# A change to a kernel

A Trainium2 kernel in Tile. Each change is traced through the code before it is run; then its result is given, and at the end why.

## The inputs

From the reference program:

~~~python
kernel_name = 'mk_xattn_seq_d4_seqx_r4_3a6ed1'
~~~

The reference program's inputs, by name, type and shape:

~~~text
x: float32 [4, 1024, 288]
ctx_1152: float32 [4, 64, 288]
mask_BxSxS2_ff0: float32 [4, 1024, 64]
L0_xattn_ln1_g: float32 [288]
L0_xattn_ln1_b: float32 [288]
L0_xattn_wq1: float32 [288, 288]
L0_xattn_bq1: float32 [288]
L0_xattn_wk1: float32 [288, 288]
L0_xattn_bk1: float32 [288]
L0_xattn_wv1: float32 [288, 288]
L0_xattn_bv1: float32 [288]
L0_xattn_wo1: float32 [288, 288]
L0_xattn_bo1: float32 [288]
L0_xattn_ln2_g: float32 [288]
L0_xattn_ln2_b: float32 [288]
L0_xattn_wq2: float32 [288, 288]
L0_xattn_bq2: float32 [288]
L0_xattn_wk2: float32 [288, 288]
L0_xattn_bk2: float32 [288]
L0_xattn_wv2: float32 [288, 288]
L0_xattn_bv2: float32 [288]
L0_xattn_wo2: float32 [288, 288]
L0_xattn_bo2: float32 [288]
L0_xattn_ln3_g: float32 [288]
L0_xattn_ln3_b: float32 [288]
L0_xattn_wfc1: float32 [1152, 288]
L0_xattn_bfc1: float32 [1152]
L0_xattn_wfc2: float32 [288, 1152]
L0_xattn_bfc2: float32 [288]
L1_xattn_Wq: float32 [288, 288]
L1_xattn_Wk: float32 [288, 288]
L1_xattn_Wv: float32 [288, 288]
L1_xattn_Wo: float32 [288, 288]
L1_xattn_Wk_vip: float32 [288, 288]
L1_xattn_Wv_vip: float32 [288, 288]
L1_xattn_Wo_vip: float32 [288, 288]
L2_xattn_ln1_g: float32 [288]
L2_xattn_ln1_b: float32 [288]
L2_xattn_Wq1: float32 [288, 288]
L2_xattn_Wk1: float32 [288, 288]
L2_xattn_Wv1: float32 [288, 288]
L2_xattn_Wo1: float32 [288, 288]
L2_xattn_bo1: float32 [288]
L2_xattn_ln2_g: float32 [288]
L2_xattn_ln2_b: float32 [288]
L2_xattn_Wq2: float32 [288, 288]
L2_xattn_Wk2: float32 [288, 288]
L2_xattn_Wv2: float32 [288, 288]
L2_xattn_Wo2: float32 [288, 288]
L2_xattn_bo2: float32 [288]
L2_xattn_ln3_g: float32 [288]
L2_xattn_ln3_b: float32 [288]
L2_xattn_Wff1: float32 [288, 2304]
L2_xattn_bff1: float32 [2304]
L2_xattn_Wff2: float32 [1152, 288]
L2_xattn_bff2: float32 [288]
L3_xattn_ln1_g: float32 [288]
L3_xattn_ln1_b: float32 [288]
L3_xattn_wq1: float32 [288, 288]
L3_xattn_bq1: float32 [288]
L3_xattn_wk1: float32 [288, 288]
L3_xattn_bk1: float32 [288]
L3_xattn_wv1: float32 [288, 288]
L3_xattn_bv1: float32 [288]
L3_xattn_wo1: float32 [288, 288]
L3_xattn_bo1: float32 [288]
L3_xattn_ln2_g: float32 [288]
L3_xattn_ln2_b: float32 [288]
L3_xattn_wq2: float32 [288, 288]
L3_xattn_bq2: float32 [288]
L3_xattn_wk2: float32 [288, 288]
L3_xattn_bk2: float32 [288]
L3_xattn_wv2: float32 [288, 288]
L3_xattn_bv2: float32 [288]
L3_xattn_wo2: float32 [288, 288]
L3_xattn_bo2: float32 [288]
L3_xattn_ln3_g: float32 [288]
L3_xattn_ln3_b: float32 [288]
L3_xattn_wfc1: float32 [1152, 288]
L3_xattn_bfc1: float32 [1152]
L3_xattn_wfc2: float32 [288, 1152]
L3_xattn_bfc2: float32 [288]
~~~

## The kernel

This version passes the check below. Parts that the changes do not touch are left out, as marked.

~~~python
import math
from contextlib import ExitStack, contextmanager
import concourse.bass as bass
import concourse.tile as tile
from concourse import mybir, bass_isa
from concourse.masks import make_identity
from concourse._compat import with_exitstack
F32 = mybir.dt.float32
BF16 = mybir.dt.bfloat16
I32 = mybir.dt.int32
AF = mybir.ActivationFunctionType
ALU = mybir.AluOpType
AX = mybir.AxisListType
PSUM = bass.MemoryType.PSUM
P = 128
B, S, C, H, D, T, FF = 4, 1024, 288, 16, 18, 64, 1152
NTB = S // P
NT = B * NTB
CK, NC3 = 96, 3
HP = 32
NG = 4
N_VIP = T - 4
MAGIC = 12582912.0
SCALE = 1.0 / math.sqrt(D)
class Net:
# ... lines 26 to 29 left out
        self.wk = None
        self.sm = ctx.enter_context(tc.tile_pool(name="small", bufs=4))
        self.idf = self.cp.tile([P, P], F32, name="idf")
# ... lines 33 to 46 left out
    def work(self, name, bufs=2):
        outer = self.wk
        with self.tc.tile_pool(name=name, bufs=bufs) as self.wk:
            yield
        self.wk = outer
    def ps2(self):
        return self.pa.tile([P, 2, 512], F32, tag="A", name="ps2")
    def ps1(self, dt=F32):
        return self.pb.tile([P, 512 if dt == F32 else 1024], dt, tag="B", name="ps1")
    def tmp(self, n, tag, dt=F32):
        return self.wk.tile([P, n], dt, tag=tag, name=tag)
    def stat(self, shape, tag):
        return self.sm.tile(shape, F32, tag=tag, name=tag)
# ... lines 60 to 69 left out
        st = self.stat([P, NTB, 6], "st")
# ... lines 71 to 78 left out
        nc.scalar.activation(y, y, AF.Exp, scale=-0.5)
# ... lines 80 to 112 left out
        kc = n // width
        am = self.stat([P, 1], "am")
        nc.vector.tensor_reduce(am, h, AX.X, ALU.max, apply_absolute_value=True)
        sc = self.stat([P, 1], "sc")
        nc.vector.tensor_scalar(sc, am, 1.0 / 127.0, 1e-8, ALU.mult, ALU.add)
        rs = self.stat([P, 1], "rs")
# ... lines 119 to 123 left out
        qT = self.wk.tile([width, kc, P], BF16, tag=f"qT{n}", name="qT")
# ... lines 125 to 140 left out
            "T": pool.tile([width, n_in // width, n_out + 1], BF16, name=f"{name}T"),
# ... lines 142 to 150 left out
        oc = n_out // CK
        width, kc, _ = w["T"].shape
# ... lines 153 to 159 left out
        sw = self.sm.tile([CK, oc], F32, tag="wsw", name="wsw")
# ... lines 161 to 169 left out
            t = self.wk.tile([CK, n_in], F32, tag=f"wt{n_in}", name="wt")
# ... lines 171 to 193 left out
                    col = self.wk.tile([CK, P], F32, tag="col", name="col")
# ... lines 195 to 206 left out
    def mm(self, out, lhs, rhs, c0, c1):
        kc = lhs.shape[1]
        for k in range(kc):
            self.nc.tensor.matmul(
                out, lhsT=lhs[:, k, :], rhs=rhs[:, k, c0:c1], start=(k == 0), stop=(k == kc - 1)
            )
# ... lines 213 to 225 left out
        ps = self.ps1()
# ... lines 227 to 230 left out
    def row_tile(self, ap, i):
        return ap[i * HP : (i + 1) * HP]
    def scores_qk(self, qT, kT, g, qt, i):
        ps = self.ps2()
# ... lines 235 to 275 left out
        ps = self.ps1()
        for tt in range(4):
# ... lines 278 to 281 left out
    def pad_tile(self, pool, name, one=False):
        t = pool.tile([P, H, HP], F32, name=name)
        self.nc.gpsimd.memset(t, 0.0)
        if one:
            self.nc.gpsimd.memset(t[:, :, D : D + 1], 1.0)
        return t
    def groups_T(self, dst, pad):
        self.transpose_f32(dst, pad.rearrange("p h d -> p (h d)"), P, NG)
# ... lines 290 to 328 left out
        ps = self.ps2()
# ... lines 330 to 363 left out
    def heads(self, ap):
        return ap.rearrange("p (h d) -> p h d", d=D)
    def per_head(self, ap, n):
        return ap.unsqueeze(2).to_broadcast([P, H, n])
    def quant_block(self, L, w, ctxT, mask, out=None):
# ... lines 369 to 371 left out
    def quant_self(self, L, w):
        tc, nc = self.tc, self.nc
        with tc.tile_pool(name=f"{L}aw", bufs=1) as wp, tc.tile_pool(name=f"{L}at", bufs=1) as at:
# ... lines 375 to 382 left out
            with tc.tile_pool(name=f"{L}ep", bufs=3) as ep, self.work(f"{L}ak"):
                qpad = at.tile([P, NTB, H, HP], F32, name="qpad")
# ... lines 385 to 391 left out
    def quant_ctx(self, L, w, ctxT, mask):
        tc, nc = self.tc, self.nc
        with ExitStack() as es:
            wp = es.enter_context(tc.tile_pool(name=f"{L}cw", bufs=1))
            ct = es.enter_context(tc.tile_pool(name=f"{L}ct", bufs=1))
# ... lines 397 to 408 left out
            with tc.tile_pool(name=f"{L}cn", bufs=2) as np_, self.work(f"{L}cnw"):
# ... lines 410 to 467 left out
    def quant_ff(self, L, w, out):
        tc, nc = self.tc, self.nc
        x = self.x
        with ExitStack() as es:
# ... lines 472 to 476 left out
            with tc.tile_pool(name=f"{L}fn", bufs=1) as np_, self.work(f"{L}fnw"):
# ... lines 478 to 506 left out
        kT = at.tile([P, NG, S], F32, tag="kT", name="kT")
# ... lines 508 to 510 left out
        stats = self.ln_stats(b, 1e-6)
# ... lines 512 to 570 left out
    def vip_block(self, w, ctxT):
        tc, nc = self.tc, self.nc
        x = self.x
        with (
            tc.tile_pool(name="vw", bufs=1) as wp,
            tc.tile_pool(name="vt", bufs=2) as vt,
            self.work("vk"),
        ):
# ... lines 579 to 587 left out
            with tc.tile_pool(name="vn", bufs=1) as np_:
# ... lines 589 to 618 left out
                    qT = vt.tile([P, NG, 512], F32, tag="qT", name="qT")
# ... lines 620 to 710 left out
        nc.scalar.activation(z, z, AF.Exp, scale=-1.0)
# ... lines 712 to 716 left out
        aT = self.wk.tile([CK, NC3, P], F32, tag="aT", name="aT")
        self.transpose_f32(aT, a, CK, NC3)
        ps = self.ps1()
# ... lines 720 to 727 left out
    def fq_self_attn(self, w):
        tc, nc = self.tc, self.nc
        with ExitStack() as es:
# ... lines 731 to 738 left out
            with tc.tile_pool(name="f1w", bufs=1) as wp, tc.tile_pool(name="f1n", bufs=2) as np_:
# ... lines 740 to 747 left out
                        hT = self.wk.tile([CK, NC3, P], F32, tag="aT", name="aT")
# ... lines 749 to 767 left out
            def operands(b, shift, values):
                qT = at.tile([P, NG, S], F32, tag="qT", name="qT")
                kT = at.tile([P, NG, S], F32, tag="kT", name="kT")
                n_in = 3 if values else 2
                for j in range(NTB):
                    y = ld.tile([P, 3 * C], F32, tag="in", name="in")
                    nc.sync.dma_start(y[:, : n_in * C], raw[b][:, j, : n_in * C])
                    for n, (pads, step, dst) in enumerate(
                        ((qpads, qstep, qT), (kpads, q["d"][:, 1:2], kT))
                    ):
                        yn = y[:, n * C : (n + 1) * C]
                        self.fq_levels(yn, q, n)
                        pd = pads[j % 2]
                        nc.vector.tensor_scalar(
                            pd[:, :, :D], self.heads(yn), q["top"][:, n : n + 1], step,
                            ALU.min, ALU.mult,
                        )
                        if n == 0 and shift:
                            nc.gpsimd.tensor_copy(
                                pd[:, :, D : D + 1], nm[:, b * NTB + j, :].unsqueeze(2)
                            )
                        self.groups_T(dst[:, :, j * P : (j + 1) * P], pd)
                    if values:
                        yn = y[:, 2 * C :]
                        nc.vector.tensor_scalar(
                            yn, yn, q["rd"][:, 2:3], MAGIC, ALU.mult, ALU.add
                        )
                        nc.vector.tensor_scalar(
                            yn, yn, MAGIC, q["zp"][:, 2:3], ALU.subtract, ALU.add
                        )
                        nc.vector.tensor_scalar(
                            v[:, j, :, :D], self.heads(yn), 0.0, 255.0, ALU.max, ALU.min
                        )
                return qT, kT
# ... lines 802 to 817 left out
            r = gp.tile([P, NT * H], F32, name="rs")
# ... lines 819 to 848 left out
    def fq_ctx_attn(self, w, ctxT):
        tc, nc = self.tc, self.nc
        with ExitStack() as es:
# ... lines 852 to 854 left out
            wo = self.load_w(gp, w["Wo2"], C, "wo")
# ... lines 856 to 863 left out
            with tc.tile_pool(name="f2n", bufs=1) as np_:
# ... lines 865 to 878 left out
                kpads = [self.pad_tile(np_, f"kpad{n}", one=True) for n in range(2)]
                for b in range(B):
# ... lines 881 to 886 left out
                    kT = self.wk.tile([P, NG, P], F32, tag="qTt", name="qTt")
# ... lines 888 to 897 left out
            with tc.tile_pool(name="f2w", bufs=1) as wp:
# ... lines 899 to 901 left out
                for b in range(B):
                    stats = self.ln_stats(b, 1e-5)
                    for j in range(NTB):
                        t = b * NTB + j
                        h = self.ln_apply(b, j, stats, g2, b2)
                        hT = self.wk.tile([CK, NC3, P], F32, tag="aT", name="aT")
# ... lines 908 to 917 left out
            qpads = [self.pad_tile(gp, f"qpad{n}") for n in range(2)]
# ... lines 919 to 936 left out
            r = gp.tile([P, NT * H], F32, name="rs")
# ... lines 938 to 942 left out
            for t in range(NT):
                b = t // NTB
                qp = qpads[t % 2]
# ... lines 946 to 950 left out
                pb = self.wk.tile([P, H, T], BF16, tag="exb", name="exb")
# ... lines 952 to 964 left out
    def fq_ff(self, w):
# ... lines 966 to 968 left out
        with (
            tc.tile_pool(name="f3w", bufs=1) as wp,
            tc.tile_pool(name="f3t", bufs=2) as ft,
            self.work("f3k"),
        ):
# ... lines 974 to 980 left out
            for b in range(B):
                stats = self.ln_stats(b, 1e-5)
                for hf in range(2):
                    hT = ft.tile([CK, NC3, 512], F32, tag="hT", name="hT")
# ... lines 985 to 1006 left out
                    for j in range(4):
                        t = b * NTB + hf * 4 + j
                        ps = self.ps1()
                        self.mm(ps[:, :C], u[:, :, j * P : (j + 1) * P], w2, 0, C)
                        nc.vector.tensor_tensor(x[:, t, :], x[:, t, :], ps[:, :C], ALU.add)
                        nc.gpsimd.tensor_tensor(x[:, t, :], x[:, t, :], bf2, ALU.add)
class General(Net):
    def __init__(self, net):
        self.tc, self.nc, self.wk = net.tc, net.nc, None
        for k in ("cp", "sm", "idf", "idb", "ones", "x"):
            setattr(self, k, getattr(net, k))
class Fast(Net):
    R_MIN, R_MAX = 1e-30, 1e25
    def __init__(self, ctx, tc):
        super().__init__(ctx, tc)
# ... lines 1022 to 1032 stand in the diff
        nc.vector.tensor_reduce(s, self.bad, AX.X, ALU.max)
        al = self.cp.tile([P, 1], F32, name="bada")
        nc.gpsimd.partition_all_reduce(al, s, P, bass_isa.ReduceOp.max)
        fl = self.cp.tile([1, 1], mybir.dt.int32, name="badi")
        nc.vector.tensor_copy(fl, al[0:1, :])
        return nc.values_load(fl[0:1, 0:1])
    @contextmanager
    def psum8(self, name):
        with self.tc.tile_pool(name=f"{name}p", bufs=8, space=PSUM) as self.pb:
            yield
    def watch_range(self, lo, hi, t, name):
        nc = self.nc
        p = t.shape[0]
        ext = self.sm.tile([p, 2], F32, tag="ext", name=name)
        nc.vector.tensor_reduce(ext[:, 0:1], t, AX.X, ALU.max)
        nc.vector.tensor_reduce(ext[:, 1:2], t, AX.X, ALU.min)
        nc.vector.tensor_scalar(ext[:, 0:1], ext[:, 0:1], hi, None, ALU.is_gt)
        nc.vector.tensor_scalar(ext[:, 1:2], ext[:, 1:2], lo, None, ALU.is_lt)
        n = self.n_bad
        self.n_bad += 1
        nc.vector.tensor_tensor(self.bad[:p, n : n + 1], ext[:, 0:1], ext[:, 1:2], ALU.max)
    def norm_stats(self, b, eps):
        nc = self.nc
        st = self.stat([P, NTB, 6], "st")
        mv = self.stat([P, NTB, 2], "mv")
        for j in range(NTB):
            nc.vector.bn_stats(st[:, j, :], self.x[:, b * NTB + j, :])
            nc.vector.bn_aggr(mv[:, j, :], st[:, j, :])
        ve = self.stat([P, NTB], "ve")
        nc.vector.tensor_scalar(ve, mv[:, :, 1], eps, None, ALU.add)
        y = self.stat([P, NTB], "lny")
        yi = y.bitcast(I32)
        nc.vector.tensor_scalar(yi, ve.bitcast(I32), 1, None, ALU.logical_shift_right)
        nc.vector.tensor_scalar(yi, yi, -1.0, float(0x5F3759DF), ALU.mult, ALU.add)
        for k in range(3):
            t = self.stat([P, NTB], "lnt")
            nc.vector.scalar_tensor_tensor(t, ve, -0.5, y, ALU.mult, ALU.mult)
            nc.vector.tensor_tensor(t, t, y, ALU.mult)
            rstd = self.stat([P, NTB], f"rstd{k}")
            nc.vector.scalar_tensor_tensor(rstd, t, 1.5, y, ALU.add, ALU.mult)
            y = rstd
        nmr = self.stat([P, NTB], "nmr")
        nc.vector.scalar_tensor_tensor(nmr, mv[:, :, 0], -1.0, rstd, ALU.mult, ALU.mult)
        return rstd, nmr
    def norm_apply(self, h, t, stats, g, beta):
        nc = self.nc
        rstd, nmr = stats
        j = t % NTB
        nc.scalar.activation(
            h, self.x[:, t, :], AF.Identity, bias=nmr[:, j : j + 1], scale=rstd[:, j : j + 1]
# ... lines 1083 to 1093 stand in the diff
        nc.vector.reciprocal(rs, sc)
        q = self.wk.tile([P, m, n], BF16, tag=f"q{tag}", name="q")
        for j in range(m):
# ... lines 1097 to 1103 stand in the diff
            now, blocks = blocks[:per], blocks[per:]
            ps = self.ps1(BF16)
            for k, (j, c) in enumerate(now):
                nc.tensor.transpose(
                    ps[:width, k * P : (k + 1) * P], q[:, j, c * width : (c + 1) * width], self.idb
                )
            k = 0
            while k < len(now):
                j, c = now[k]
                r = min(kc - c, len(now) - k)
                if c == 0 and r == kc:
                    nt = (len(now) - k) // kc
                    nc.scalar.copy(
                        qT[:, :, j * P : (j + nt) * P].rearrange("p c (a t) -> p a c t", a=nt),
                        ps[:width, k * P : (k + nt * kc) * P].rearrange(
                            "p (a c t) -> p a c t", a=nt, c=kc
                        ),
                    )
                    k += nt * kc
                else:
                    nc.scalar.copy(
                        qT[:, c : c + r, j * P : (j + 1) * P],
                        ps[:width, k * P : (k + r) * P].rearrange("p (c t) -> p c t", c=r),
                    )
                    k += r
        return qT, sc
    def level_weight(self, pool, np_, parts, n_in, width, name, p=CK, spread=True):
        nc = self.nc
        n_out = sum(wd.shape[0] for wd, _ in parts)
        kc = n_in // width
        w = {"T": pool.tile([width, kc, n_out], BF16, name=f"{name}T")}
        if spread:
            w["sw"] = pool.tile([P, n_out], F32, name=f"{name}sw")
            w["b"] = pool.tile([P, n_out], F32, name=f"{name}b")
        col0 = 0
        for wd, bias in parts:
            no = wd.shape[0]
            oc = no // p
            if spread:
                nc.gpsimd.dma_start(w["b"][:, col0 : col0 + no], bias.partition_broadcast(P))
            wn = np_.tile([p, oc, n_in], F32, tag=f"wn{oc}", name="wn")
            nc.sync.dma_start(wn, wd.rearrange("(c p) i -> p c i", p=p))
            mx = self.sm.tile([p, oc], F32, tag="wmx", name="wmx")
            mn = self.sm.tile([p, oc], F32, tag="wmn", name="wmn")
            nc.vector.tensor_reduce(mx, wn, AX.X, ALU.max)
            nc.vector.tensor_reduce(mn, wn, AX.X, ALU.min)
            sw = (self.sm if spread else pool).tile([p, oc], F32, tag=f"wsw{oc}", name="wsw")
            nc.vector.tensor_tensor(sw, mx, mn, ALU.subtract)
            nc.vector.tensor_scalar(sw, sw, 1.0 / 255.0, 1e-8, ALU.mult, ALU.add)
            rsw = self.sm.tile([p, oc], F32, tag="wrsw", name="wrsw")
            nc.vector.reciprocal(rsw, sw)
            lo = self.sm.tile([p, oc], F32, tag="wlo", name="wlo")
            nc.vector.tensor_tensor(lo, mn, rsw, ALU.mult)
            nc.vector.tensor_scalar(lo, lo, -1.0, MAGIC, ALU.mult, ALU.add)
            nc.vector.tensor_scalar(lo, lo, MAGIC, -1.0, ALU.subtract, ALU.mult)
            hi = self.sm.tile([p, oc], F32, tag="whi", name="whi")
            nc.vector.tensor_scalar(hi, lo, 255.0, None, ALU.add)
            self.watch_range(-256.0, 1.0, lo, "wext")
            for c in range(oc):
                t = self.wk.tile([p, n_in], F32, tag=f"wt{n_in}", name="wt")
# ... lines 1164 to 1167 left out
                for k0 in range(0, kc, 8):
                    m = min(8, kc - k0)
                    ps = self.ps1(BF16)
                    for k in range(m):
                        nc.tensor.transpose(
                            ps[:width, k * p : (k + 1) * p],
                            q[:, (k0 + k) * width : (k0 + k + 1) * width],
# ... lines 1175 to 1188 left out
                    col = self.wk.tile([p, P], F32, tag="col", name="col")
# ... lines 1190 to 1203 left out
    def level_residual(self, qT, sc, w, t, j):
        nc = self.nc
        ps = self.ps1()
        self.mm(ps[:, :C], qT[:, :, j * P : (j + 1) * P], w["T"], 0, C)
        y = self.tmp(C, "y")
        nc.vector.scalar_tensor_tensor(y, ps[:, :C], sc[:, j : j + 1], w["sw"], ALU.mult, ALU.mult)
        nc.gpsimd.tensor_tensor(self.x[:, t, :], self.x[:, t, :], y, ALU.add)
    def add_bias(self, t, bias):
        xt = self.x[:, t, :]
        self.nc.gpsimd.tensor_tensor(xt, xt, bias, ALU.add)
    def heads_out(self, t0, m, oT, rs, wo):
        nc = self.nc
        a = self.wk.tile([P, m, C], F32, tag="a", name="a")
        for j in range(m):
            ps = self.ps1()
            for g in range(NG):
                nc.tensor.transpose(
                    ps[:, g * P : (g + 1) * P], oT[:, g, j * P : (j + 1) * P], self.idf
                )
            o = ps.rearrange("p (h d) -> p h d", d=HP)
            r = rs[:, t0 + j]
            nc.vector.reciprocal(r, o[:, :, D : D + 1])
            nc.vector.tensor_tensor(
                self.heads(a[:, j, :]), o[:, :, :D], r.to_broadcast([P, H, D]), ALU.mult
            )
            self.add_bias(t0 + j, wo["b"])
# ... lines 1230 to 1304 stand in the diff
            wp = es.enter_context(tc.tile_pool(name=f"{L}cw", bufs=1))
            g2 = self.load_bc(wp, w["ln2_g"], C, "g2")
            b2 = self.load_bc(wp, w["ln2_b"], C, "b2")
            kbd = wp.tile([P, B, NG, 2 * T], F32, name="kbd")
            vbd = wp.tile([P, B, 8, 2, HP], F32, name="vbd")
# ... lines 1310 to 1312 left out
            rs = wp.tile([P, NT, H, 1], F32, name="rs")
            with tc.tile_pool(name=f"{L}cn", bufs=2) as np_, self.work(f"{L}cnw"):
                msk = np_.tile([P, NT, T], F32, name="msk")
# ... lines 1316 to 1320 left out
                self.watch_range(0.0, 0.0, msk.rearrange("p t k -> p (t k)"), "mext")
                wq = self.level_weight(
                    wp, np_, [(w["wq2p"], None)], C, CK, "wq2", p=P, spread=False
                )
                bq2 = np_.tile([P, NG], F32, name="bq2")
                nc.sync.dma_start(bq2, w["bq2p"])
                wo = self.level_weight(wp, np_, [(w["wo2"], w["bo2"])], C, CK, "wo2")
# ... lines 1328 to 1369 left out
            for b in range(B):
                stats = self.norm_stats(b, 1e-5)
                for hf in range(2):
                    t0 = b * NTB + hf * 4
# ... lines 1374 to 1376 left out
                    hT, sc = self.levels_T(h, CK, "i")
                    srep = self.over_tokens(sc)
                    qT = self.wk.tile([P, NG, 512], F32, tag="qTc", name="qTc")
                    oT = self.wk.tile([P, NG, 512], F32, tag="oTc", name="oTc")
# ... lines 1381 to 1391 left out
                    for g in range(NG):
                        e = self.wk.tile([P, 2, 512], F32, tag="ec", name="ec", bufs=4)
                        for pr in range(2):
# ... lines 1395 to 1403 left out
                            nc.scalar.activation(
                                e[:, pr, :], ps, AF.Exp, bias=kb[:, b, g, pr : pr + 1], scale=SCALE
# ... lines 1406 to 1410 left out
                                lhsT=vbd[:, b, 2 * g + pr].rearrange("p r d -> p (r d)"),
                                rhs=e[:, pr, :],
                                start=True,
                                stop=True,
                            )
# ... lines 1416 to 1422 stand in the diff
        for j in range(m):
            col = self.tmp(P, "scol")
            nc.vector.tensor_scalar(col, self.ones, sc[:, j : j + 1], None, ALU.mult)
# ... lines 1426 to 1432 stand in the diff
        nc = self.nc
        for g in range(NG):
            ps = self.ps1()
            n = len(pairs) * NC3
            for k in range(n):
                ctx, w = pairs[k // NC3]
                nc.tensor.matmul(
                    ps[:, : B * T].rearrange("p (b k) -> p b k", b=B),
                    lhsT=w[:, k % NC3, g * P : (g + 1) * P],
                    rhs=ctx[:, k % NC3, :, 0, :],
# ... lines 1443 to 1445 left out
            for i in range(4):
                rows = slice(i * HP, (i + 1) * HP)
                c0 = i % 2 * T
                dst = kbd[rows, :, g, c0 : c0 + T]
                src = ps[rows, : B * T].rearrange("p (b k) -> p b k", b=B)
                if bias is None:
                    nc.vector.tensor_copy(dst, src)
                else:
                    nc.vector.tensor_scalar(dst, src, bias[rows, g : g + 1], None, ALU.add)
    def quant_ff(self, L, w, out):
        tc, nc = self.tc, self.nc
        x = self.x
        with ExitStack() as es:
# ... lines 1459 to 1461 left out
            with tc.tile_pool(name=f"{L}fn", bufs=1) as np_, self.work(f"{L}fnw"):
# ... lines 1463 to 1465 left out
            for b in range(B):
                stats = self.norm_stats(b, 1e-5)
                for j0 in range(0, NTB, 2):
                    t0 = b * NTB + j0
# ... lines 1470 to 1472 left out
                    hT, sc = self.levels_T(h, CK, "i")
                    ff = self.wk.tile([P, 2, FF], F32, tag="ff", name="ff")
                    for j in range(2):
                        self.add_bias(t0 + j, w2["b"])
                        for n in range(3):
                            cols = slice(n * 384, (n + 1) * 384)
                            ps = self.ps1()
                            self.mm(
                                ps[:, :384],
                                hT[:, :, j * P : (j + 1) * P],
# ... lines 1483 to 1486 left out
                            nc.vector.scalar_tensor_tensor(
                                ff[:, j, cols], ps[:, :384], sc[:, j : j + 1], w1["sw"][:, cols],
# ... lines 1489 to 1491 left out
                        nc.scalar.activation(ff[:, j, :], ff[:, j, :], AF.Gelu)
                    fT, fc = self.levels_T(ff, P, "f")
                    for j in range(2):
                        t = t0 + j
# ... lines 1496 to 1553 stand in the diff
        rstep = gp.tile([P, 1], F32, name="rstep")
        nc.vector.reciprocal(rstep, step)
        r = gp.tile([P, NT * H], F32, name="rs")
        nc.vector.reciprocal(r, flat(sums))
        self.watch_range(self.R_MIN, self.R_MAX, r, "wr")
        u = flat(mi)
        nc.scalar.activation(u, u, AF.Exp, scale=step)
# ... lines 1561 to 1565 left out
        parts = gp.tile([P, 3, NT * H], BF16, name="parts")
# ... lines 1567 to 1577 left out
        ps = self.ps1(BF16)
# ... lines 1579 to 1590 left out
        ps = self.ps1()
# ... lines 1592 to 1648 left out
    def vip_block(self, w, ctxT):
        tc, nc = self.tc, self.nc
        x = self.x
        with ExitStack() as es:
# ... lines 1653 to 1660 left out
            with tc.tile_pool(name="vn", bufs=1) as np_, self.work("vk0"):
# ... lines 1662 to 1673 left out
                for n, (kv, ko) in enumerate((("Wvp", "Wop"), ("Wv_vipp", "Wo_vipp"))):
                    wv = self.load_w(np_, w[kv], NG * P, kv)
# ... lines 1676 to 1679 left out
                    wo = np_.tile([P, NG, C], F32, name=ko)
                    nc.sync.dma_start(wo, w[ko].rearrange("(g p) o -> p g o", p=P))
                    wos.append(wo)
                for b in range(B):
                    for g in range(NG):
                        pss = [self.ps1() for _ in range(2)]
# ... lines 1686 to 1698 left out
            for b in range(B):
                for hf in range(2):
                    t0 = b * NTB + hf * 4
# ... lines 1702 to 1705 left out
                    qT = self.wk.tile([P, NG, 512], F32, tag="qT", name="qT")
                    pss = [self.ps1() for _ in range(NG)]
# ... lines 1708 to 1763 left out
    def fq_ctx_attn(self, w, ctxT):
        tc, nc = self.tc, self.nc
        x = self.x
        with ExitStack() as es:
            pool = lambda name, bufs: es.enter_context(tc.tile_pool(name=name, bufs=bufs))
            gp = pool("f2g", 1)
            wo = gp.tile([P, NG, C], F32, name="wo")
# ... lines 1771 to 1780 left out
            with tc.tile_pool(name="f2n", bufs=1) as np_:
# ... lines 1782 to 1784 left out
                kT = np_.tile([P, NG, B, T], F32, name="kT")
# ... lines 1786 to 1835 left out
            with tc.tile_pool(name="f2q", bufs=1) as qp, self.work("f2k0"):
# ... lines 1837 to 1839 left out
                with tc.tile_pool(name="f2m", bufs=1) as np_:
# ... lines 1841 to 1847 left out
                            hT = self.wk.tile([P, 3, 512], F32, tag="hT", name="hT")
# ... lines 1849 to 1866 left out
                step = gp.tile([P, 1], F32, name="step")
# ... lines 1868 to 1940 left out
    def fq_self_attn(self, w):
        tc, nc = self.tc, self.nc
        with ExitStack() as es:
# ... lines 1944 to 1946 left out
            wo = gp.tile([P, NG, C], F32, name="wo")
# ... lines 1948 to 1952 left out
            with tc.tile_pool(name="f1w", bufs=1) as wp, tc.tile_pool(name="f1n", bufs=2) as np_:
# ... lines 1954 to 1956 left out
                for b in range(B):
                    stats = self.ln_stats(b, 1e-5)
                    for j in range(NTB):
                        t = b * NTB + j
                        h = self.ln_apply(b, j, stats, g1, b1)
                        hT = self.wk.tile([CK, NC3, P], F32, tag="aT", name="aT")
# ... lines 1963 to 1973 left out
            step = gp.tile([P, 1], F32, name="step")
# ... lines 1975 to 1977 left out
            qk = gp.tile([P, B, 2, NG, S], BF16, name="qk")
            v = gp.tile([P, NT, C + HP - D], BF16, name="v")
            nc.gpsimd.memset(v[:, :, C:], 0.0)
            with tc.tile_pool(name="f1l", bufs=3) as ld, tc.tile_pool(name="f1a", bufs=1) as at:
# ... lines 1982 to 1985 left out
                for b in range(B):
                    for j in range(NTB):
# ... lines 1988 to 1991 left out
                        for n in range(3):
                            yn = y[:, n * C : (n + 1) * C]
                            self.fq_levels(yn, q, n)
                            dst, src = (
# ... lines 1996 to 2008 left out
            with tc.tile_pool(name="f1e", bufs=3) as ep:
# ... lines 2010 to 2027 left out
            at, ep = pool("f1o", 1), pool("f1p", 3)
# ... lines 2029 to 2031 left out
            for b in range(B):
# ... lines 2033 to 2035 left out
                oT = at.tile([P, NG, S], F32, tag="oT", name="oT")
# ... lines 2037 to 2042 left out
    def attend_levels(self, ep, qT, kT, v, b, oT, step):
        nc = self.nc
        accs = {}
        def values(g, qh, kt, pr, e):
            if (kt, pr) == (0, 0):
                accs[g, qh] = self.ps1()
            acc = accs[g, qh]
            for j in range(2):
                i = 2 * pr + j
                h = 4 * g + i
                nc.tensor.matmul(
                    acc[i * HP : (i + 1) * HP, :],
                    lhsT=v[:, b * NTB + kt, h * D : h * D + HP],
                    rhs=e[:, j, :],
                    start=(kt == 0),
                    stop=(kt == NTB - 1),
                )
            if (kt, pr) == (NTB - 1, 1):
                nc.vector.tensor_copy(oT[:, g, qh * 512 : (qh + 1) * 512], acc)
        late = []
# ... lines 2063 to 2083 left out
        for st in late:
            values(*st)
@with_exitstack
def tile_blocks(ctx: ExitStack, tc: tile.TileContext, a: dict, out: bass.AP):
# ... lines 2088 to 2113 left out
    with tc.If(again > 0):
        gen = General(net)
        load_x()
        with gen.psum("psg"):
            gen.quant_block("gL0", own("L0_"), a["ctxT"], a["mask"])
            gen.vip_block(own("L1_"), a["ctxT"])
            gen.fq_block(own("L2_"), a["ctxT"])
            gen.quant_block("gL3", own("L3_"), a["ctxT"], a["mask"], out)
def _layouts(inputs):
    import numpy as np
    i = {k: np.asarray(v) for k, v in inputs.items()}
    def pad_heads(wT):
        full = np.zeros((wT.shape[0], H, HP), wT.dtype)
        full[:, :, :D] = wT.reshape(-1, H, D)
        return full.reshape(-1, H * HP)
    def rows3(w):
        return np.concatenate([w[:256]] + [w[256:]] * 4)
    a = {
        "x": i["x"].reshape(B * S, C),
        "ctxT": i["ctx_1152"].reshape(B * T, C).T,
        "mask": i["mask_BxSxS2_ff0"],
    }
    for L in ("L0", "L3"):
        w = {k[len(L) + 7 :]: v for k, v in i.items() if k.startswith(f"{L}_xattn_")}
# ... lines 2138 to 2145 stand in the diff
        a[f"L1_{k}"] = pad_heads(w[k].T)
    for k in ("Wv", "Wv_vip", "Wo", "Wo_vip"):
        a[f"L1_{k}"] = w[k].T
    for k in ("Wv", "Wv_vip"):
        a[f"L1_{k}p"] = pad_heads(w[k].T)
    for k in ("Wo", "Wo_vip"):
        a[f"L1_{k}p"] = pad_heads(w[k]).T
    a["L1_Wq3"] = rows3(pad_heads(w["Wq"].T))
    w = {k[len("L2_xattn_") :]: v for k, v in i.items() if k.startswith("L2_xattn_")}
    w["Wqkv1"] = np.concatenate([w.pop("Wq1"), w.pop("Wk1"), w.pop("Wv1")], axis=1)
    w["Wkv2"] = np.concatenate([w["Wk2"], w["Wv2"]], axis=1)
    w["Wk2p"] = pad_heads(w["Wk2"])
    w["Wq23"] = rows3(pad_heads(w["Wq2"]))
    w["Wo2p"] = pad_heads(w["Wo2"].T).T
    w["Wo1p"] = pad_heads(w["Wo1"].T).T
    w["bff1"] = w["bff1"].reshape(2 * FF // P, P).T
    a |= {f"L2_{k}": v for k, v in w.items()}
    return {k: np.ascontiguousarray(v) for k, v in a.items()}
# ... lines 2164 to 2178 left out
~~~

## The check

Each version is built for the chip and then run in the instruction-level simulator with its race detector on. The run must end, and the outputs must be finite and agree with the reference within bounds. A version can fail by a data race, a semaphore race, a deadlock, NaN or inf, wrong values, a read of memory that it has not written, or a refusal by the build. The simulator fills memory that was never written with NaN and refuses most reads of bytes that still belong to an earlier tile. Tile gives a tile its slot at its first write; tiles of one tag take their slots in the order in which the code first writes them, while other ready work may be reordered; a deadlock over slots is found when the kernel is built. The race detector takes semaphore waits and drains, with what follows from them, as order. Queue order serves between TensorE's matmuls and transposes, except in the row-tile case below; on another engine it does not order a compute instruction's write after an earlier compute instruction's read, whatever the distance. It also counts as data races, when nothing orders them, two engines on one PSUM bank and 32-partition quadrant, reads included; two matmuls from different row tiles of one tiling mode into one bank and quadrant; and two Pool instructions in which different Q7 cores both read or both write the same 16 partitions, the cores being counted from each operand's start partition. A wait on an engine's compute instruction covers its earlier compute instructions. Most reads of SBUF or PSUM bytes last written under another tensor's name are refused, padding included.

## Change 1, to the kernel above

~~~diff
--- before.py
+++ after.py
@@ -1022,11 +1022,6 @@
         self.bad = self.cp.tile([P, 32], F32, name="bad")
         self.n_bad = 0
         self.nc.vector.memset(self.bad, 0.0)
-    @contextmanager
-    def psum_attn(self, name):
-        pool = lambda n: self.tc.tile_pool(name=f"{name}{n}", bufs=1, space=PSUM)
-        with pool("s4") as p4, pool("s3") as p3, pool("acc") as pc:
-            yield p4, p3, pc
     def verdict(self):
         nc = self.nc
         s = self.cp.tile([P, 1], F32, name="bads")
@@ -1083,11 +1078,11 @@
         )
         nc.gpsimd.tensor_tensor(h, h, g, ALU.mult)
         nc.gpsimd.tensor_tensor(h, h, beta, ALU.add)
-    def levels_T(self, h, width, tag):
+    def levels_T(self, h, width, tag, qT=None):
         nc = self.nc
         _, m, n = h.shape
         kc = n // width
-        sc = self.stat([P, m], f"sc{tag}")
+        sc = self.sm.tile([P, m], F32, tag=f"sc{tag}", name="sc", bufs=10)
         nc.vector.tensor_reduce(sc, h, AX.X, ALU.max, apply_absolute_value=True)
         nc.vector.tensor_scalar(sc, sc, 1.0 / 127.0, 1e-8, ALU.mult, ALU.add)
         rs = self.stat([P, m], f"rs{tag}")
@@ -1097,7 +1092,8 @@
             t = self.tmp(n, f"qt{tag}")
             nc.vector.tensor_scalar(t, h[:, j, :], rs[:, j : j + 1], MAGIC, ALU.mult, ALU.add)
             nc.vector.tensor_scalar(q[:, j, :], t, MAGIC, None, ALU.subtract)
-        qT = self.wk.tile([width, kc, m * P], BF16, tag=f"qT{tag}", name="qT")
+        if qT is None:
+            qT = self.wk.tile([width, kc, m * P], BF16, tag=f"qT{tag}", name="qT")
         blocks = [(j, c) for j in range(m) for c in range(kc)]
         per = 1024 // P // kc * kc if kc < 8 else 8
         while blocks:
@@ -1230,75 +1226,200 @@
         qT, sc = self.levels_T(a, CK, "o")
         for j in range(m):
             self.level_residual(qT, sc, wo, t0 + j, j)
+    @contextmanager
+    def psum_attn(self, name):
+        with (
+            self.tc.tile_pool(name=f"{name}s", bufs=3, space=PSUM) as self.pa,
+            self.tc.tile_pool(name=f"{name}b", bufs=2, space=PSUM) as self.pb,
+        ):
+            yield
     def quant_self(self, L, w):
         tc, nc = self.tc, self.nc
-        with tc.tile_pool(name=f"{L}aw", bufs=1) as wp, tc.tile_pool(name=f"{L}at", bufs=1) as at:
+        with ExitStack() as es:
+            pool = lambda name, bufs: es.enter_context(tc.tile_pool(name=name, bufs=bufs))
+            wp, at = pool(f"{L}aw", 1), pool(f"{L}at", 2)
             with self.psum8(f"{L}w"):
                 g1 = self.load_bc(wp, w["ln1_g"], C, "g1")
                 b1 = self.load_bc(wp, w["ln1_b"], C, "b1")
                 with tc.tile_pool(name=f"{L}an", bufs=2) as np_, self.work(f"{L}anw"):
-                    wqkv = self.level_weight(
-                        wp, np_, [(w[f"w{k}1"], w[f"b{k}1"]) for k in "qkv"], C, CK, "wqkv"
+                    wqk = []
+                    for k in "qk":
+                        m = self.level_weight(
+                            wp, np_, [(w[f"w{k}1p"], None)], C, CK, f"w{k}1", p=P, spread=False
+                        )
+                        m["b"] = wp.tile([P, NG], F32, name=f"b{k}1")
+                        nc.sync.dma_start(m["b"], w[f"b{k}1p"])
+                        wqk.append(m)
+                    wv = self.level_weight(wp, np_, [(w["wv1"], w["bv1"])], C, CK, "wv1")
+                    wo = self.level_weight(wp, np_, [(w["wo1"], w["bo1"])], C, CK, "wo1")
+            ep = pool(f"{L}ep", 6)
+            es.enter_context(self.work(f"{L}ak"))
+            rs = wp.tile([P, NT, H, 1], F32, name="rs")
+            es.enter_context(self.psum_attn(f"{L}x"))
+            def levels(b):
+                hT = at.tile([CK, NC3, S], BF16, tag="hT", name="hT")
+                srep = at.tile([P, S], F32, tag="srep", name="srep")
+                scs = []
+                state[b] = {"hT": hT, "srep": srep, "sc": scs}
+                stats = self.norm_stats(b, 1e-6)
+                yield
+                for j in range(0, NTB, 2):
+                    h = self.wk.tile([P, 2, C], F32, tag="h", name="h")
+                    for n in range(2):
+                        self.norm_apply(h[:, n, :], b * NTB + j + n, stats, g1, b1)
+                    cols = slice(j * P, (j + 2) * P)
+                    _, sc = self.levels_T(h, CK, "i", hT[:, :, cols])
+                    scs.append(sc)
+                    yield
+                    self.over_tokens(sc, srep[:, cols])
+                    yield
+            def values(b):
+                st = state[b]
+                v = at.tile([P, NTB, H * (D + 1) + HP - D - 1], F32, tag="v", name="v")
+                st["v"] = v
+                nc.gpsimd.memset(v[:, :, H * (D + 1) :], 0.0)
+                vh = v[:, :, : H * (D + 1)].rearrange("p j (h d) -> p j h d", d=D + 1)
+                nc.gpsimd.memset(vh[:, :, :, D : D + 1], 1.0)
+                for j in range(NTB):
+                    ps = self.ps1()
+                    self.mm(ps[:, :C], st["hT"][:, :, j * P : (j + 1) * P], wv["T"], 0, C)
+                    y = self.tmp(C, "y")
+                    sc = st["sc"][j // 2][:, j % 2 : j % 2 + 1]
+                    nc.vector.scalar_tensor_tensor(
+                        y, ps[:, :C], sc, wv["sw"], ALU.mult, ALU.mult
                     )
-                    wo = self.level_weight(wp, np_, [(w["wo1"], w["bo1"])], C, CK, "wo")
-            with tc.tile_pool(name=f"{L}ep", bufs=4) as ep, self.work(f"{L}ak"):
-                qpads = [self.pad_tile(at, f"qpad{n}") for n in range(2)]
-                kpads = [self.pad_tile(at, f"kpad{n}") for n in range(2)]
-                v = at.tile([P, NTB, H, HP], F32, name="v")
-                nc.gpsimd.memset(v, 0.0)
-                nc.gpsimd.memset(v[:, :, :, D : D + 1], 1.0)
-                rs = at.tile([P, NT, H, 1], F32, name="rs")
-                for b in range(B):
-                    qT = at.tile([P, NG, S], F32, tag="qT", name="qT")
-                    kT = at.tile([P, NG, S], F32, tag="kT", name="kT")
-                    oT = at.tile([P, NG, S], F32, tag="oT", name="oT")
-                    with self.psum8(f"{L}p{b}"):
-                        self.self_operands(b, g1, b1, wqkv, qpads, kpads, qT, kT, v)
-                    with self.psum_attn(f"{L}x{b}") as pools:
-                        self.attend(ep, pools, qT, kT, v, oT)
-                    with self.psum8(f"{L}o{b}"):
-                        for j in range(0, NTB, 2):
-                            self.heads_out(
-                                b * NTB + j, 2, oT[:, :, j * P : (j + 2) * P], rs, wo
-                            )
-                self.watch_range(
-                    self.R_MIN, self.R_MAX, rs.rearrange("p t h o -> p (t h o)"), "wt"
-                )
-    def self_operands(self, b, g1, b1, wqkv, qpads, kpads, qT, kT, v):
-        nc = self.nc
-        stats = self.norm_stats(b, 1e-6)
-        for j in range(NTB):
-            if j % 2 == 0:
-                h = self.wk.tile([P, 2, C], F32, tag="h", name="h")
-                for n in range(2):
-                    self.norm_apply(h[:, n, :], b * NTB + j + n, stats, g1, b1)
-                hT, sc = self.levels_T(h, CK, "i")
-            y = self.tmp(3 * C, "yqkv")
-            for n in range(2):
+                    nc.gpsimd.tensor_tensor(
+                        vh[:, j, :, :D], self.heads(y), self.heads(wv["b"]), ALU.add
+                    )
+                    yield
+            def operands(b, g):
+                st = state[b]
+                qk = []
+                for k, m in zip("qk", wqk):
+                    d = at.tile([P, S], F32, tag=f"{k}T", name=f"{k}T")
+                    qk.append(d)
+                    for hf in range(2):
+                        cols = slice(hf * 512, (hf + 1) * 512)
+                        ps = self.ps1()
+                        for c in range(NC3):
+                            nc.tensor.matmul(
+                                ps,
+                                lhsT=m["T"][:, c, g * P : (g + 1) * P],
+                                rhs=st["hT"][:, c, cols],
+                                start=(c == 0),
+                                stop=(c == NC3 - 1),
+                            )
+                        nc.vector.scalar_tensor_tensor(
+                            d[:, cols], ps, m["sw"][:, g : g + 1], st["srep"][:, cols],
+                            ALU.mult, ALU.mult,
+                        )
+                        nc.vector.tensor_scalar(
+                            d[:, cols], d[:, cols], m["b"][:, g : g + 1], None, ALU.add
+                        )
+                        yield
+                st["qk", g] = qk
+            def output(b):
+                a = state[b]["a"]
+                for j in range(0, NTB, 2):
+                    for n in range(2):
+                        self.add_bias(b * NTB + j + n, wo["b"])
+                    aT, sc = self.levels_T(a[:, j : j + 2, :], CK, "o")
+                    yield
+                    for n in range(2):
+                        self.level_residual(aT, sc, wo, b * NTB + j + n, n)
+                        yield
+                del state[b]
+            def heads_done(b, g, qh, acc):
+                o = self.tmp(512, "oT")
+                nc.vector.tensor_copy(o, acc)
                 ps = self.ps1()
-                self.mm(
-                    ps[:, :432],
-                    hT[:, :, j % 2 * P : (j % 2 + 1) * P],
-                    wqkv["T"],
-                    n * 432,
-                    (n + 1) * 432,
-                )
-                nc.vector.scalar_tensor_tensor(
-                    y[:, n * 432 : (n + 1) * 432],
-                    ps[:, :432],
-                    sc[:, j % 2 : j % 2 + 1],
-                    wqkv["sw"][:, n * 432 : (n + 1) * 432],
+                for tt in range(4):
+                    nc.tensor.transpose(
+                        ps[:, tt * P : (tt + 1) * P], o[:, tt * P : (tt + 1) * P], self.idf
+                    )
+                o = ps.rearrange("p (t i d) -> p t i d", t=4, i=4)
+                t0 = b * NTB + qh * 4
+                r = rs[:, t0 : t0 + 4, 4 * g : 4 * g + 4, :]
+                nc.vector.reciprocal(r, o[:, :, :, D : D + 1])
+                nc.vector.tensor_tensor(
+                    state[b]["a"][:, qh * 4 : qh * 4 + 4, g * 72 : (g + 1) * 72].rearrange(
+                        "p t (i d) -> p t i d", d=D
+                    ),
+                    o[:, :, :, :D],
+                    r.to_broadcast([P, 4, 4, D]),
                     ALU.mult,
-                    ALU.mult,
-                )
-            qp, kp = qpads[j % 2], kpads[j % 2]
-            for n, dst in enumerate((qp[:, :, :D], kp[:, :, :D], v[:, j, :, :D])):
-                cols = slice(n * C, (n + 1) * C)
-                nc.gpsimd.tensor_tensor(
-                    dst, self.heads(y[:, cols]), self.heads(wqkv["b"][:, cols]), ALU.add
-                )
-            self.groups_T(qT[:, :, j * P : (j + 1) * P], qp)
-            self.groups_T(kT[:, :, j * P : (j + 1) * P], kp)
+                )
+            state = {}
+            side = []
+            def step(n=1):
+                while side and n:
+                    if next(side[0], side) is side:
+                        side.pop(0)
+                    else:
+                        n -= 1
+            def run(gen):
+                for _ in gen:
+                    pass
+            late = []
+            def weigh(b, g, qh, kt, es_):
+                st = state[b]
+                if kt == 0:
+                    st["acc"] = self.ps1()
+                acc = st["acc"]
+                for i in range(4):
+                    h = 4 * g + i
+                    nc.tensor.matmul(
+                        acc[i * HP : (i + 1) * HP, :],
+                        lhsT=st["v"][:, kt, h * (D + 1) : h * (D + 1) + HP],
+                        rhs=es_[i // 2][:, i % 2, :],
+                        start=(kt == 0),
+                        stop=(kt == NTB - 1),
+                    )
+                if kt == NTB - 1:
+                    heads_done(b, g, qh, acc)
+                    if (g, qh) == (NG - 1, 1):
+                        side.append(output(b))
+            run(levels(0))
+            run(operands(0, 0))
+            run(values(0))
+            for b in range(B):
+                state[b]["a"] = at.tile([P, NTB, C], F32, tag="a", name="a")
+                for g in range(NG):
+                    if g + 1 < NG:
+                        side.insert(0, operands(b, g + 1))
+                    elif b + 1 < B:
+                        while side:
+                            step()
+                        side.append(operands(b + 1, 0))
+                    if g == 1 and b + 1 < B:
+                        side.append(levels(b + 1))
+                        side.append(values(b + 1))
+                    qT, kT = state[b]["qk", g]
+                    for qh in range(2):
+                        for kt in range(NTB):
+                            pss = [self.ps2() for _ in range(2)]
+                            for i in range(4):
+                                nc.tensor.matmul(
+                                    pss[i // 2][:, i % 2, :],
+                                    lhsT=self.row_tile(kT, i)[:, kt * P : (kt + 1) * P],
+                                    rhs=self.row_tile(qT, i)[:, qh * 512 : (qh + 1) * 512],
+                                    start=True,
+                                    stop=True,
+                                )
+                            es_ = []
+                            for ps in pss:
+                                e = ep.tile([P, 2, 512], F32, tag="e", name="e")
+                                nc.scalar.activation(e, ps, AF.Exp, scale=SCALE)
+                                es_.append(e)
+                            late.append((b, g, qh, kt, es_))
+                            if len(late) > 1:
+                                weigh(*late.pop(0))
+                            step()
+            while late:
+                weigh(*late.pop(0))
+            while side:
+                step()
+            self.watch_range(self.R_MIN, self.R_MAX, rs.rearrange("p t h o -> p (t h o)"), "wt")
     def quant_ctx(self, L, w, ctxT, mask):
         tc, nc = self.tc, self.nc
         with ExitStack() as es:
@@ -1416,7 +1537,7 @@
                         nc.scalar.copy(oT[:, g, :], ps)
                     self.heads_out(t0, 4, oT, rs, wo)
             self.watch_range(self.R_MIN, self.R_MAX, rs.rearrange("p t h o -> p (t h o)"), "wt")
-    def over_tokens(self, sc):
+    def over_tokens(self, sc, srep=None):
         nc = self.nc
         m = sc.shape[1]
         ps = self.ps1()
@@ -1426,7 +1547,8 @@
             nc.tensor.matmul(
                 ps[:, j * P : (j + 1) * P], lhsT=col, rhs=self.idf, start=True, stop=True
             )
-        srep = self.wk.tile([P, m * P], F32, tag="srep", name="srep")
+        if srep is None:
+            srep = self.wk.tile([P, m * P], F32, tag="srep", name="srep")
         nc.scalar.copy(srep, ps[:, : m * P])
         return srep
     def pair_keys(self, kbd, pairs, bias=None):
@@ -1496,58 +1618,6 @@
                         self.level_residual(fT, fc, w2, t, j)
                         if out is not None:
                             nc.sync.dma_start(out[t * P : (t + 1) * P, :], x[:, t, :])
-    def attend(self, ep, pools, qT, kT, v, oT):
-        nc = self.nc
-        p4, p3, pc = pools
-        items = [
-            (g, qh, kt, i)
-            for g in range(NG)
-            for qh in range(2)
-            for kt in range(NTB)
-            for i in range(4)
-        ]
-        sets = []
-        while items:
-            n = 4 - len(sets) % 2
-            sets.append(items[:n])
-            items = items[n:]
-        accs = {}
-        def values(st, e):
-            for j, (g, qh, kt, i) in enumerate(st):
-                if (kt, i) == (0, 0):
-                    accs[g, qh] = pc.tile([P, 512], F32, tag="acc", name="acc")
-                acc = accs[g, qh]
-                nc.tensor.matmul(
-                    acc[i * HP : (i + 1) * HP, :],
-                    lhsT=v[:, kt, 4 * g + i, :],
-                    rhs=e[:, j, :],
-                    start=(kt == 0),
-                    stop=(kt == NTB - 1),
-                )
-                if (kt, i) == (NTB - 1, 3):
-                    nc.vector.tensor_copy(oT[:, g, qh * 512 : (qh + 1) * 512], acc)
-        late = []
-        for s, st in enumerate(sets):
-            n = len(st)
-            if s % 2 == 0:
-                ps = p4.tile([P, 4, 512], F32, tag="s4", name="s4")
-            else:
-                ps = p3.tile([P, 3, 512], F32, tag="s3", name="s3")
-            for j, (g, qh, kt, i) in enumerate(st):
-                nc.tensor.matmul(
-                    ps[:, j, :],
-                    lhsT=self.row_tile(kT, i)[:, g, kt * P : (kt + 1) * P],
-                    rhs=self.row_tile(qT, i)[:, g, qh * 512 : (qh + 1) * 512],
-                    start=True,
-                    stop=True,
-                )
-            e = ep.tile([P, 4, 512], F32, tag="e", name="e")
-            nc.scalar.activation(e[:, :n, :], ps[:, :n, :], AF.Exp, scale=SCALE)
-            late.append((st, e))
-            if len(late) > 2:
-                values(*late.pop(0))
-        for st in late:
-            values(*st)
     def prob_shift(self, gp, mi, sums, step):
         nc = self.nc
         flat = lambda ap: ap.rearrange("p t h -> p (t h)")
@@ -2138,8 +2208,9 @@
         w["wk2"] = pad_heads(w["wk2"].T)
         w["bk2"] = pad_heads(w["bk2"][None, :]).reshape(NG, P).T
         w["wv2"] = w["wv2"].T
-        w["wq2p"] = pad_heads(w["wq2"].T).T
-        w["bq2p"] = pad_heads(w["bq2"][None, :]).reshape(NG, P).T
+        for k in ("q2", "q1", "k1"):
+            w[f"w{k}p"] = pad_heads(w[f"w{k}"].T).T
+            w[f"b{k}p"] = pad_heads(w[f"b{k}"][None, :]).reshape(NG, P).T
         a |= {f"{L}_{k}": v for k, v in w.items()}
     w = {k[len("L1_xattn_") :]: v for k, v in i.items() if k.startswith("L1_xattn_")}
     for k in ("Wq", "Wk", "Wk_vip"):
~~~

### Trace

1. The diff in order.
 - The old `psum_attn` (4+3+1 banks) goes. A new one opens `self.pa` with 3 buffers and `self.pb` with 2.
 - `levels_T` takes an optional `qT`; `sc` moves to `self.sm` with `bufs=10`.
 - `quant_self` is rewritten. q and k become two padded weights (`p=P, spread=False`), while v and o stay spread. `at` gets 2 buffers and `ep` 6. Side work runs as generators between score steps.
 - `self_operands` and `attend` go. `over_tokens` takes an optional `srep`.
 - `_layouts` adds `wq1p`, `wk1p`, `bq1p`, `bk1p`.

2. PSUM count. `ps2` is [P, 2, 512] F32, which is 2 banks, and three of them take 6. `ps1` is one bank (512 F32 or 1024 BF16), and two take 2. The total is 8, the whole of PSUM. The set-up phase uses `psum8`, which closes before `psum_attn` opens.

3. Could the accumulator starve tag "B"? At kt = 0 `weigh` takes one slot for eight trips; side work uses the other. Each step's `ps1` is written and evacuated inside that step: `levels_T` has kc = 3, m = 2, so 6 blocks fit per = 6, one tile. At kt = 7 `heads_done` copies `acc` to `o` before its own `ps1`. No side tile stays open across a yield, so slots drawn from a free pool suffice.

4. Matmul placement. Scores for i = 0..3 go to `pss[i // 2][:, i % 2, :]`, four separate banks, so no two row tiles of one trip share a bank. The values write `acc[i * HP : (i + 1) * HP, :]` with K = 128: different column tiles, different quadrants of one bank, each with its own `start`. The Trainium skill says zero regions go by bank and quadrant, so the four groups do not clear one another.

5. Generator order. After `run(operands(0, 0))`, at b = 0, g = 0, `operands(0, 1)` is put first. It yields 4 times, and 16 steps run per g; the fifth `next` sets `st["qk", g]`, well before g = 1 reads it. At g = 3 `levels(b+1)` and `values(b+1)` are already used up before `operands(b+1, 0)` is appended; the `while side` loop only guards this. `output(b)` is appended when the last late item is weighed, in the second trip of the next batch's first g, or after the loops for b = 3. It is drained before the next g = 3 or by the final loop. `del state[b]` comes after its last use.

6. `v` bounds: width 16·19 + 32 − 19 = 317. For h = 15, 285 + 32 = 317, exactly the end. The tail is memset, the ones column is memset, and the rest is written per j. Every byte read has a writer under this name.

7. `watch_range` columns: formerly q, k, v, o weights plus `rs`, 5 calls; now q, k, v, o plus `rs`, again 5. The 32 columns of `bad` see no growth here.

8. Now the two non-spread weights. Question: does each keep its own scale tile? The layout makes `wq1p` as `pad_heads(w.T).T`, shape [512, 288]. In `level_weight`, no = 512, p = 128, oc = 4. The scale is allocated by `sw = (self.sm if spread else pool).tile([p, oc], F32, tag=f"wsw{oc}", name="wsw")`. With `spread=False` the pool is the first argument, `wp`, and the tag is "wsw4", which does not contain the weight's name.

9. Slots of that tag: `wp, at = pool(f"{L}aw", 1), pool(f"{L}at", 2)`, so `wp` has one buffer per tag. The loop `for k in "qk"` calls `level_weight(wp, ...)` twice, so both q's `sw` and k's `sw` ask for the one "wsw4" slot. The other tiles are distinct: `wq1T` against `wk1T`, `bq1` against `bk1`. The passing kernel made just one such call per `wp`, for `wq2` in `quant_ctx`, so one slot served there.

10. How long does q's `sw` live? The lines that put it into the returned dict in the non-spread case are left out. The use is printed: `operands` reads `m["sw"][:, g : g + 1]` for both entries of `wqk`, as [P, 1] scalars for g = 0..3. In the non-spread branch no other printed line makes `w["sw"]`, and drawing `sw` from the persistent pool fits keeping it. On that reading q's tile is read in every `operands(b, g)`, the last at b = 3, g = 3.

11. Follow the wait. k's `sw` is first written by `nc.vector.tensor_tensor(sw, mx, mn, ALU.subtract)` in set-up. Its slot comes free only when every accessor of q's `sw` is done.
 - Could those q reads all run ahead? q for g = 0 and g = 1 fill the two "qT" slots.
 - q for g = 2 needs the slot of g = 0, released after the g = 0 scores.
 - Those scores read `kT` for g = 0, which is written with k's `sw`.
 - k's `sw` cannot get its slot until q for g = 2 and later have read q's `sw`.
 
 The cycle is closed, and reordering ready work does not break it.

12. Remaining places, briefly. `sci` holds 4 tiles per batch against 10 slots. `hT`, `srep`, `v` and `a` have two slots, one per batch in flight. The `at` pool is about 2 × 37.8 KB and `ep` about 24 KB; the full SBUF sum cannot be formed from the printed lines. `over_tokens` copies into a written slice of `srep` by the scalar engine, which may read PSUM.

13. Weighing. The single finding is the shared tag "wsw4" in a one-buffer pool holding two tiles that must live together. It lies in set-up of the first block and is the same on every schedule; slot deadlocks are detected at build, ahead of any numeric or race check. What remains uncertain is the unseen line storing `w["sw"]`. The forecast is a deadlock found while the kernel is built.

Verdict before the run: it deadlocks (chance of passing: 5 in 100).

### Result

The version deadlocked.

~~~text
DeadlockException: Deadlock detected!
Tile v_2799 (needed by I-2800, InstMemset from kernel.py::1280) is waiting for a slot of tag 'v' (without tag= or offset=, a tile's tag is its name) of pool 'L0at' (bufs=2); all of that tag's slots are held by v_1329, v_588.
Tile wsw_169 (needed by I-170, InstTensorTensor from kernel.py::1147) is waiting for a slot of tag 'wsw4' of pool 'L0aw' (bufs=1); all of that tag's slots are held by wsw_103.
Tile col_292 (needed by I-293, InstTensorScalarPtr from kernel.py::1186) is waiting for a slot of tag 'col' (without tag= or offset=, a tile's tag is its name) of pool 'L0anw' (bufs=2); all of that tag's slots are held by col_286, col_289.
Tile scol_485 (needed by I-486, InstTensorScalarPtr from kernel.py::1546) is waiting for a slot of tag 'scol' (without tag= or offset=, a tile's tag is its name) of pool 'L0ak' (bufs=2); all of that tag's slots are held by scol_450, scol_453.
Tile q_504 (needed by I-507, InstTensorScalarPtr from kernel.py::1094) is waiting for a slot of tag 'qi' of pool 'L0ak' (bufs=2); all of that tag's slots are held by q_434, q_469.
Tile qti_540 (needed by I-541, InstTensorScalarPtr from kernel.py::1093) is waiting for a slot of tag 'qti' (without tag= or offset=, a tile's tag is its name) of pool 'L0ak' (bufs=2); all of that tag's slots are held by qti_505, qti_508.
Tile h_1130 (needed by I-1131, InstActivation from kernel.py::1076) is waiting for a slot of tag 'h' (without tag= or offset=, a tile's tag is its name) of pool 'L0ak' (bufs=2); all of that tag's slots are held by h_1067, h_527.
If the tiles on a line above must be live at the same time, raise bufs= for their tag or give some of them another tag.
  line 2246, in kernel: with tile.TileContext(nc) as tc:
~~~

## Trying a fix

Steps 8 to 11 found this fault: wsw_169 of k waits for tag 'wsw4' of pool 'L0aw' (bufs=1), held by wsw_103 of q. Both scales must live together, so the non-spread tag has to carry the weight's name.

~~~diff
--- before.py
+++ after.py
@@ -1144,5 +1144,6 @@
             nc.vector.tensor_reduce(mx, wn, AX.X, ALU.max)
             nc.vector.tensor_reduce(mn, wn, AX.X, ALU.min)
-            sw = (self.sm if spread else pool).tile([p, oc], F32, tag=f"wsw{oc}", name="wsw")
+            tag = f"wsw{oc}" if spread else f"{name}sw"
+            sw = (self.sm if spread else pool).tile([p, oc], F32, tag=tag, name="wsw")
             nc.vector.tensor_tensor(sw, mx, mn, ALU.subtract)
             nc.vector.tensor_scalar(sw, sw, 1.0 / 255.0, 1e-8, ALU.mult, ALU.add)
~~~

The tags become "wq1sw" and "wk1sw", one slot each, so k's scale no longer waits for q's reads. The spread branch keeps its rotating tag, and `quant_ctx` still has one such tile. The extra slot holds four F32 values per partition. The other waits in the message look downstream: `v` has two slots for two batches, and `col` and `scol` rotate. A race or wrong value hidden by the failed build, or left-out lines, remain the risk. Chance of passing: 84 in 100.

The patched version passed the check.

The pass confirms that the shared slot was the only fault that stopped the build, and that the other listed waits hung on it; it gives no SBUF total, and the patched version was not run on a chip. The patch cures the fault and gives up one small extra slot. "has to carry the weight's name" is too strong: `bufs=2` for the non-spread tag would also give two slots.

## Why change 1 failed

The rule comes from the message and the code: tiles that live at the same time need enough `bufs` for their tag, or different tags. Before the change the printed code made one non-spread call per pool, for `wq2p`, so a tag built from the chunk count alone was enough. The spread weights draw a tag of the same form from `self.sm`, which has four buffers.

On a chip. The build stops while the instructions are being ordered, so no program exists and nothing reaches a chip.

The trace in hindsight. Steps 8 to 11 decided it, and both the message and the passing patched version bear them out.

Step 1 is false in "`sc` moves to `self.sm`": `stat` already drew from `self.sm`, and apart from the tile's name only `bufs` changes, from 4 to 10.

Step 5 is false in "in the second trip of the next batch's first g": `late` already holds the last item, so the first trip's append makes two and weighs it in that first trip.

Step 11 routes the cycle through the "qT" slots. The message lists no `qT` tile waiting, so ordering likely stalled earlier; the step's cycle still shows that no release is possible.

Step 10 inferred the left-out storing of `w["sw"]`; the slot still held by q's scale supports it. The SBUF sum that step 12 left open fits in the patched version, since it was built. No second fault showed.

To carry over. When a helper that allocates a long-lived tile under a tag that its calls can share is called more than once with the same pool, count the tiles of that tag that must live together against that tag's `bufs` (the pool's, unless the tile call gives its own).
